# A change to a kernel

A Trainium2 kernel in raw Bass. Each change is traced through the code before it is run; then its result is given, and at the end why.

## The inputs

From the reference program:

~~~python
kernel_name = 'mk_decoder_postln_d4_seqx_r8_4b12df'
~~~

The reference program's inputs, by name, type and shape:

~~~text
x: float32 [32, 128, 128]
ctx_768: float32 [32, 128, 96]
mask_BxS_bf1: bool [32, 128]
mask_BxS2_bf1: bool [32, 128]
L0_attn_Wq: float32 [128, 128]
L0_attn_bq: float32 [128]
L0_attn_Wk: float32 [128, 128]
L0_attn_bk: float32 [128]
L0_attn_Wv: float32 [128, 128]
L0_attn_bv: float32 [128]
L0_attn_Wp: float32 [128, 128]
L0_attn_bp: float32 [128]
L0_attn_bias_table: float32 [249, 16]
L0_attn_temperature: float32 [1]
L0_xattn_Wq: float32 [128, 128]
L0_xattn_Wk: float32 [96, 128]
L0_xattn_Wv: float32 [96, 128]
L0_xattn_W_film_in: float32 [128, 256]
L0_xattn_b_film_in: float32 [256]
L0_xattn_W_film_out: float32 [128, 256]
L0_xattn_b_film_out: float32 [256]
L0_xattn_g_norm_in: float32 [128]
L0_xattn_b_norm_in: float32 [128]
L0_xattn_g_norm_out: float32 [128]
L0_xattn_b_norm_out: float32 [128]
L0_xattn_g_ffn: float32 [128]
L0_xattn_b_ffn: float32 [128]
L0_xattn_W1: float32 [128, 512]
L0_xattn_b1: float32 [512]
L0_xattn_W2: float32 [512, 128]
L0_xattn_b2: float32 [128]
L0_xattn_log_dt: float32 [128]
L0_xattn_A_re: float32 [128, 64]
L0_xattn_A_im: float32 [128, 64]
L0_xattn_C_re: float32 [128, 64]
L0_xattn_C_im: float32 [128, 64]
L0_xattn_D_skip: float32 [128]
L0_xattn_mod_gate: float32 []
L0_ffn_slot_init: float32 [64, 128]
L0_ffn_slot_scale: float32 [64, 1]
L0_ffn_w1: float32 [64, 256]
L0_ffn_b1: float32 [64]
L0_ffn_w2: float32 [64, 64]
L0_ffn_b2: float32 [64]
L0_ffn_gru_wih: float32 [384, 128]
L0_ffn_gru_whh: float32 [384, 128]
L0_ffn_gru_bih: float32 [384]
L0_ffn_gru_bhh: float32 [384]
L0_ffn_wv: float32 [128, 128]
L0_ffn_bv: float32 [128]
L0_ffn_wo: float32 [128, 128]
L0_ffn_bo: float32 [128]
L0_ffn_tau: float32 [1]
L1_attn_Wq: float32 [128, 128]
L1_attn_bq: float32 [128]
L1_attn_Wk: float32 [128, 128]
L1_attn_bk: float32 [128]
L1_attn_Wv: float32 [128, 128]
L1_attn_bv: float32 [128]
L1_attn_Wo: float32 [128, 128]
L1_attn_bo: float32 [128]
L1_xattn_Wq: float32 [128, 512]
L1_xattn_Wk: float32 [96, 512]
L1_xattn_Wv: float32 [96, 512]
L1_xattn_Wout: float32 [512, 128]
L1_xattn_bout: float32 [128]
L1_ffn_ln1_w: float32 [128]
L1_ffn_ln2_w: float32 [128]
L1_ffn_Wq: float32 [128, 128]
L1_ffn_Wk: float32 [128, 32]
L1_ffn_Wv: float32 [128, 32]
L1_ffn_Wo: float32 [128, 128]
L1_ffn_Wr: float32 [128, 8]
L1_ffn_Wg: float32 [8, 128, 256]
L1_ffn_Wu: float32 [8, 128, 256]
L1_ffn_Wd: float32 [8, 256, 128]
L2_attn_Wq: float32 [128, 128]
L2_attn_bq: float32 [128]
L2_attn_Wk: float32 [128, 128]
L2_attn_bk: float32 [128]
L2_attn_Wv: float32 [128, 128]
L2_attn_bv: float32 [128]
L2_attn_Wo: float32 [128, 128]
L2_attn_bo: float32 [128]
L2_xattn_Wq: float32 [128, 128]
L2_xattn_bq: float32 [128]
L2_xattn_Wk: float32 [96, 128]
L2_xattn_bk: float32 [128]
L2_xattn_Wv: float32 [96, 128]
L2_xattn_bv: float32 [128]
L2_xattn_W1: float32 [128, 256]
L2_xattn_b1: float32 [256]
L2_xattn_W2: float32 [256, 128]
L2_xattn_b2: float32 [128]
L2_ffn_We: float32 [8, 128, 128]
L2_ffn_be: float32 [8, 128]
L2_ffn_Wg: float32 [8, 128]
L2_ffn_bg: float32 [8]
L3_attn_W_qkv: float32 [128, 3072]
L3_attn_W_out: float32 [1024, 128]
L3_xattn_Wq: float32 [128, 128]
L3_xattn_bq: float32 [128]
L3_xattn_Wk: float32 [96, 128]
L3_xattn_bk: float32 [128]
L3_xattn_Wv: float32 [96, 128]
L3_xattn_bv: float32 [128]
L3_xattn_Wo: float32 [128, 128]
L3_xattn_bo: float32 [128]
L3_ffn_gate_w: float32 [8, 128]
L3_ffn_gate_b: float32 [8]
L3_ffn_expert_w: float32 [8, 128, 128]
L3_ffn_expert_b: float32 [8, 128]
~~~

## The kernel

This version passes the check below. Parts that the changes do not touch are left out, as marked.

~~~python
from contextlib import ExitStack
import numpy as np
import concourse.bass as bass
from concourse import mybir
ALU = mybir.AluOpType
ACT = mybir.ActivationFunctionType
AX = mybir.AxisListType
F32 = mybir.dt.float32
BF16 = mybir.dt.bfloat16
U8 = mybir.dt.uint8
U32 = mybir.dt.uint32
P = 128
# ... lines 13 to 16 left out
D64 = 64
NE = 8
# ... lines 19 to 33 left out
        self.nc, self.last, self.of = nc, {}, (0, "")
# ... lines 35 to 38 left out
        self.last, self.of = {}, (self.of[0] + 1, name)
    def one(self, name, per, steps):
        if name not in self.last:
            c = Count(self.nc.alloc_semaphore(name=f"{self.of[1]}{self.of[0]}_{name}"), 0, per)
        else:
            old, old_steps = self.last[name]
            c = Count(old.sem, old.base + old.per * old_steps, per)
        self.last[name] = (c, steps)
        return c
    def pair(self, name, per=1, steps=STEPS):
        return [self.one(f"{name}{s}", per, steps) for s in range(2)]
    def ring(self, name, n, per, steps=STEPS):
        return [self.one(f"{name}{r}", per, steps) for r in range(n)]
def rows(v):
    return np.broadcast_to(np.asarray(v).reshape(1, -1), (P, np.asarray(v).size))
def col(v):
    return np.asarray(v).reshape(-1, 1)
def head_mask():
    return (np.arange(P)[:, None] // D8 == np.arange(H16)[None, :]).astype(np.float32)
def chunks(w):
    c = w.shape[0] // P
    return w.reshape(c, P, w.shape[1]).transpose(1, 0, 2).reshape(P, -1)
def turned_rows(a, blocks):
    return np.roll(a, 32 * blocks, axis=0)
def spread64():
    p, j, m = np.arange(P)[:, None, None], np.arange(4)[None, :, None], np.arange(P)[None, None, :]
    return ((p % 32 == j) & (p // 32 % 2 == m // D64)).astype(np.float32).reshape(P, -1)
# ... lines 66 to 72 stand in the diff
        A.append((stage, name, np.asarray(a)))
    g = lambda n: np.asarray(I[n])
    put("const", "ident", np.eye(P, dtype=np.float32))
    put("const", "head_mask", head_mask())
    upper = np.where(np.arange(P)[None, :] > np.arange(P)[:, None], NEG, 0.0).astype(np.float32)
    put("const", "iota8", rows(np.tile(np.arange(NE, dtype=np.float32), NB)))
    put("const", "ones", np.ones((P, P), np.float32))
    inside = np.arange(P)[:, None]
    put("const", "mask4", (inside // D8 % 4 == np.arange(4)[None, :]).astype(np.float32))
    put("const", "sel4", (inside % 32 == np.arange(4)[None, :]).astype(np.float32))
    put("const", "ones4", rows(np.repeat(np.eye(4), D8, 1).reshape(-1)).astype(np.float32))
    put("const", "sums4", rows(np.tile(np.eye(4), (1, 8)).reshape(-1)).astype(np.float32))
    put("const", "causal", np.concatenate([upper, upper.T], 1))
    n = "L0_attn_"
    for w in ("Wq", "Wk", "Wv"):
        put(0, n + w, g(n + w))
    put(0, n + "Wo", g(n + "Wp"))
    put(0, n + "bq", col(g(n + "bq")))
    put(0, n + "bk", col(g(n + "bk")))
    put(0, n + "bv", col(g(n + "bv")))
    put(0, n + "bo", rows(g(n + "bp")))
    put(0, n + "temp", rows(g(n + "temperature")))
    rel = np.clip(np.arange(P)[:, None] - np.arange(P)[None, :] + P - 1, 0, g(n + "bias_table").shape[0] - 1)
    bias = g(n + "bias_table")[rel]
    bias_qk = bias.transpose(0, 2, 1).reshape(P, 4, -1)
    put(0, n + "bias_qk", np.concatenate([turned_rows(bias_qk[:, i], i) for i in range(4)], 1))
    put(0, n + "bias_kq", bias.transpose(1, 2, 0).reshape(P, -1))
    n = "L1_ffn_"
    kv = (np.arange(P) // (4 * D8)) * D8 + np.arange(P) % D8
    swap = np.arange(P) ^ (D8 // 2)
# ... lines 103 to 109 left out
    inv = (1.0 / 10000.0 ** (np.arange(0, D8, 2, dtype=np.float32) / np.float32(D8))).astype(np.float32)
    ang = (np.arange(P, dtype=np.float32)[None, :] * inv[np.arange(P) % (D8 // 2)][:, None]).astype(np.float32)
    sign = np.where(np.arange(P) % D8 < D8 // 2, -1.0, 1.0)[:, None]
    cos, sin = np.cos(ang).astype(np.float32), (sign * np.sin(ang)).astype(np.float32)
# ... lines 114 to 124 left out
    put(2, n + "bih", g(n + "gru_bih").reshape(3, P).T)
    put(2, n + "bhh", g(n + "gru_bhh").reshape(3, P).T)
# ... lines 127 to 144 left out
    put(1, n + "b1", g(n + "b1").reshape(4, P).T)
    put(1, n + "W2", chunks(g(n + "W2")))
    put(1, n + "b2", rows(g(n + "b2")))
    for w in ("log_dt", "D_skip"):
        put(1, n + w, col(g(n + w)))
    for w in ("A_re", "A_im", "C_re", "C_im"):
        put(1, n + w, g(n + w))
    put(1, n + "gate", rows(g(n + "mod_gate")))
    put(1, n + "flip", np.eye(P, dtype=np.float32)[::-1])
    n = "L1_attn_"
    put(3, n + "Wq", g(n + "Wq").T)
    put(3, n + "Wkv", np.concatenate([g(n + "Wk").T, g(n + "Wv").T], 1))
    put(3, n + "Wo", g(n + "Wo").T)
    put(3, n + "bq", col(g(n + "bq")))
    put(3, n + "bkv", rows(np.concatenate([g(n + "bk"), g(n + "bv")])))
    put(3, n + "bo", col(g(n + "bo")))
    pos = np.arange(NB, dtype=np.float32)[:, None]
    div = np.exp(np.arange(0, DM, 2, dtype=np.float32) * np.float32(-np.log(10000.0) / DM))
    pe = np.zeros((NB, DM), np.float32)
    pe[:, 0::2], pe[:, 1::2] = np.sin(pos * div), np.cos(pos * div)
    put(3, "positions", pe.T)
    blocks = np.kron(np.eye(DM // D16), np.ones((D16, D16))).astype(np.float32)
    heads = np.kron(np.eye(DM // D16), np.ones((D16, 1))).astype(np.float32)
    put(3, n + "blocks", np.concatenate([blocks, heads], 1))
    n = "L1_xattn_"
    for w in ("Wq", "Wk", "Wv"):
        put(4, n + w, g(n + w))
    put(4, n + "Wo", chunks(g(n + "Wout")))
# ... lines 173 to 178 stand in the diff
    put(5.5, n + "Wg", g(n + "Wg").transpose(1, 0, 2).reshape(DM, -1))
    put(5.5, n + "Wu", g(n + "Wu").transpose(1, 0, 2).reshape(DM, -1))
    put(5.5, n + "Wd", g(n + "Wd").reshape(NE, 2, P, DM).transpose(2, 0, 1, 3).reshape(P, -1))
    n = "L2_attn_"
    put(6, n + "Wq", g(n + "Wq"))
    put(6, n + "Wkv", np.concatenate([g(n + "Wk"), g(n + "Wv")], 1))
    put(6, n + "Wo", g(n + "Wo"))
    put(6, n + "bq", col(g(n + "bq")))
    put(6, n + "bkv", rows(np.concatenate([g(n + "bk"), g(n + "bv")])))
    put(6, n + "bo", rows(g(n + "bo")))
    put(6, n + "blocks", np.kron(np.eye(H16), np.full((D8, D8), 1.0 / (P * D8))).astype(np.float32))
    n = "L2_ffn_"
    put(8, n + "We", g(n + "We").transpose(2, 0, 1).reshape(DM, -1))
    be4 = np.zeros((4, NE, 4, DM), np.float32)
    for j in range(4):
        be4[j, :, j, :] = g(n + "be")
    put(8, n + "be4", be4.reshape(4 * NE, 4 * DM))
    put(8, n + "Wg", g(n + "Wg").T)
    put(8, n + "bg", rows(g(n + "bg")))
    n = "L3_ffn_"
    put(11, n + "gate_w", g(n + "gate_w").T)
    put(11, n + "gate_b", rows(g(n + "gate_b")))
    put(11, n + "expert_w", g(n + "expert_w").transpose(2, 0, 1).reshape(DM, -1))
    put(11, n + "expert_b", g(n + "expert_b").T)
    n = "L3_attn_"
    qkv = g(n + "W_qkv").reshape(DM, 3, -1)
    split = qkv.reshape(DM, 3, 4, 4, D64 // 2, 2).transpose(0, 1, 2, 5, 3, 4).reshape(DM, 3, -1)
# ... lines 206 to 209 left out
    freq = (1.0 / 10000.0 ** (np.arange(0, D64, 2) / D64)).astype(np.float32)
    ang = (np.arange(P, dtype=np.float32)[None, :] * freq[np.arange(P) % (D64 // 2)][:, None]).astype(np.float32)
    cos, sin = np.cos(ang).astype(np.float32), np.sin(ang).astype(np.float32)
# ... lines 213 to 221 left out
    put(7, n + "b1", g(n + "b1").reshape(2, P).T)
# ... lines 223 to 232 left out
class Kernel:
    def __init__(self, nc, ctx, table, pack, x, ctxT, masks, out):
# ... lines 235 to 251 left out
        self.psum = ctx.enter_context(nc.psum_tensor("psum", [P, 8, 512], F32))
        self.bank = [self.psum[:, i, :] for i in range(8)]
# ... lines 254 to 266 left out
    def sb(self, name, shape, dt):
        return self.ctx.enter_context(self.nc.sbuf_tensor(name, shape, dt))
    def w(self, name):
        stage, r, o, c = self.place[name]
        tile = self.consts if stage == "const" else self.weights[BUFFER[stage]]
        return tile[0:r, o:o + c]
# ... lines 273 to 280 left out
def load_stage(k):
    nc = k.nc
    with nc.Block() as block:
# ... lines 284 to 296 left out
        def _(dve):
# ... lines 298 to 301 left out
            for b0 in (0, D64):
# ... lines 303 to 359 left out
def attention8(k, stage, name, cross=False, bias=False, mlp=False, grouped=None, scale=D8 ** -0.5):
# ... lines 361 to 363 left out
    with ExitStack() as ctx:
        def sb(what, shape, dt=F32):
            return ctx.enter_context(nc.sbuf_tensor(f"{name}_{what}", shape, dt))
        def event(what):
            return sig.one(what, 1, 1).sem
# ... lines 369 to 378 left out
        rd = sb("rd", [P, 2 * P])
# ... lines 380 to 401 left out
        A, B, C, D = (k.bank[i] for i in range(4))
# ... lines 403 to 405 left out
        scores = [k.psum[:, 4 + 2 * u:6 + 2 * u, :] for u in range(2)]
# ... lines 407 to 417 left out
        pv_ps, rd_sb, o_sb = event("pv_ps"), event("rd_sb"), event("o_sb")
# ... lines 419 to 431 left out
        with nc.Block() as block:
# ... lines 433 to 536 left out
            def _(act):
# ... lines 538 to 558 left out
                def evict_v(p):
# ... lines 560 to 564 left out
                    for s in range(2):
                        last = nc.scalar.activation(
                            vz[:, p % 2, s, :, :, 0:D8],
                            C[:, P * s:P * s + P].rearrange("p (g i d) -> p g i d", i=4, d=D8), ACT.Copy)
# ... lines 569 to 585 left out
                def exponentials(n):
                    for u in range(2):
# ... lines 588 to 595 left out
                        nc.scalar.activation(unit, scores[u], ACT.Exp, scale=scale).then_inc(p_sb, 1)
# ... lines 597 to 640 left out
            def _(dve):
# ... lines 642 to 646 left out
                def maxima(n):
                    for u in range(2):
# ... lines 649 to 651 left out
                        nc.vector.tensor_reduce(
                            nm[:, n % 2, :].rearrange("p (g c) -> p g c", g=4)[:, 2 * u:2 * u + 2, 0:4],
                            scores[u].rearrange("p g (i q) -> p g i q", q=P),
                            AX.X, ALU.max, negate=True).then_inc(max_sb, 1)
                def add_bias(n):
                    for u in range(2):
# ... lines 658 to 660 left out
                        nc.vector.tensor_tensor(
                            pT[:, n % 2, 8 * u:8 * u + 8, :].rearrange("p (g i) q -> p g (i q)", g=2), scores[u],
                            k.w(name + "bias_kq")[:, 1024 * u:1024 * u + 1024].rearrange("p (g c) -> p g c", g=2),
                            ALU.add).then_inc(biased_sb, 1)
                def normalised(p):
                    dve.wait_ge(pv_ps, 2 * p + 2)
                    nc.vector.reciprocal(rd[:], D[:, 2 * P:4 * P]).then_inc(rd_sb, 1)
                    dve.wait_ge(rd_sb, p + 1)
                    if p >= 2:
                        dve.wait_ge((hid_ps if mlp else y_ps), p - 1)
                    nc.vector.tensor_tensor(oT[:, p % 2, :], D[:, 0:2 * P], rd[:], ALU.mult).then_inc(o_sb, 1)
                def residual(p):
# ... lines 673 to 678 left out
                    nc.vector.tensor_tensor(res[:, b], C[:, 2 * P:4 * P].rearrange("p (s d) -> p s d", s=2),
# ... lines 680 to 709 left out
                if bias:
# ... lines 711 to 713 left out
                    nc.vector.tensor_scalar(sc[:, 2:3], sc[:, 0:1], float(np.float32(np.sqrt(DM))), None,
                                            ALU.mult).then_inc(temp_sb, 1)
                    dve.wait_ge(temp_sb, 2)
                    nc.vector.reciprocal(sc[:, 1:2], sc[:, 2:3]).then_inc(temp_sb, 1)
# ... lines 718 to 762 left out
            def _(pe):
# ... lines 764 to 796 left out
                def project_v(p):
# ... lines 798 to 803 left out
                    for s in range(2):
                        last = nc.tensor.matmul(C[:, P * s:P * s + P], context(p)[:, P * s:P * s + P],
                                                k.w(name + "Wv"), start=True, stop=True)
                    last.then_inc(v_ps, 1)
                def spread(u, addend):
                    for j in range(4):
                        for g in (2 * u, 2 * u + 1):
                            i = (j + g) % 4
                            nc.tensor.matmul(k.bank[4 + g][32 * j:32 * j + 32, :],
                                             k.ident_bf[32 * i:32 * i + 32, 32 * i:32 * i + 32],
                                             addend[32 * i:32 * i + 32, g].rearrange("p h q -> p (h q)"), start=True,
                                             stop=False, skip_group_check=True)
                def score_roughly(n, halves):
# ... lines 817 to 819 left out
                    for u in halves:
                        if n >= 1:
                            pe.wait_ge(drained, 2 * n - 1 + u)
                        if bias:
                            spread(u, bias16[:].rearrange("p (g h q) -> p g h q", g=4, h=4))
                        if rope:
                            spread(u, masks[:, 0])
# ... lines 827 to 833 left out
                def score(n, turned_before):
                    b, s = n // 2 % 2, n % 2
                    pe.wait_ge(xT_sb, turned_before)
                    for u in range(2):
# ... lines 838 to 842 left out
                        if rope:
                            spread(u, masks[:, 1])
# ... lines 845 to 888 left out
                def project_out(p, projected):
# ... lines 890 to 893 left out
                    for s in range(2):
                        y = C[:, 2 * P + P * s:3 * P + P * s]
# ... lines 896 to 971 left out
def attention64_rope(k, stage, name, scale=D64 ** -0.5):
# ... lines 973 to 977 left out
    with ExitStack() as ctx:
        def sb(what, shape, dt=F32):
            return ctx.enter_context(nc.sbuf_tensor(f"{name}_{what}", shape, dt))
        def event(what):
            return sig.one(what, 1, 1).sem
# ... lines 983 to 986 left out
        v = sb("v", [P, 2, 2, H16 * D64])
# ... lines 988 to 991 left out
        rd = sb("rd", [P, P])
# ... lines 993 to 998 left out
        proj, A, C, ring = k.bank[0:2], k.bank[2], k.bank[3], k.bank[4:8]
# ... lines 1000 to 1002 left out
        scores = [k.psum[:, 4 + 2 * u:6 + 2 * u, :] for u in range(2)]
# ... lines 1004 to 1011 left out
        den_ps, rd_sb, over_ps = event("den_ps"), event("rd_sb"), event("over_ps")
# ... lines 1013 to 1018 left out
        with nc.Block() as block:
# ... lines 1020 to 1061 left out
            def _(act):
# ... lines 1063 to 1073 left out
                def evict_v(p, i):
                    act.wait_ge(v_ps, 4 * p + i + 1)
                    if p >= 2 and i == 0:
                        act.wait_ge(over_ps, 2 * p - 2)
# ... lines 1078 to 1087 left out
                def exponentials(n):
                    for u in range(2):
# ... lines 1090 to 1092 left out
                        nc.scalar.activation(pT[:, 2 * u:2 * u + 2].rearrange("p i j q -> p i (j q)"), scores[u], ACT.Exp,
                                             scale=scale).then_inc(p_sb, 1)
                def evict_over(n):
                    act.wait_ge(over_ps, n + 1)
# ... lines 1097 to 1107 left out
                for n in range(NB):
# ... lines 1109 to 1111 left out
                    first = 4 * (n % 2)
                    for u in range(first, first + 2 if p < LAST else 0):
                        cast(p + 1, u)
                    evict_over(n)
                    for u in range(first + 2, first + 4 if p < LAST else 0):
# ... lines 1117 to 1123 left out
            def _(dve):
# ... lines 1125 to 1132 left out
                def maxima(n):
                    for u in range(2):
# ... lines 1135 to 1137 left out
                        nc.vector.tensor_reduce(
                            nm[:, n % 2, :].rearrange("p (g c) -> p g c", g=4)[:, 2 * u:2 * u + 2, 0:4],
                            scores[u].rearrange("p g (j q) -> p g j q", q=P),
                            AX.X, ALU.max, negate=True).then_inc(max_sb, 1)
                def inverted(n):
                    dve.wait_ge(den_ps, n + 1)
                    if n >= 1:
                        dve.wait_ge(over_ps, n)
                    nc.vector.reciprocal(rd[:], C[:, 0:P]).then_inc(rd_sb, 1)
# ... lines 1147 to 1156 left out
                def residual(n):
# ... lines 1158 to 1161 left out
                    nc.vector.tensor_tensor(res[:, b, s, :], C[:, 2 * P:3 * P], k.X[:, n, :],
# ... lines 1163 to 1204 left out
            def _(pe):
# ... lines 1206 to 1288 left out
                def weigh(n):
# ... lines 1290 to 1293 left out
                    for e in range(2):
                        pe.wait_ge(p_sb, 2 * n + e + 1)
                        for c in range(e, H16 // 2, 2):
                            for h in (2 * c, 2 * c + 1):
                                nc.tensor.matmul(ring[e][64 * (h % 2):64 * (h % 2) + 64, P * (c // 2):P * (c // 2) + P],
                                                 v[:, p % 2, s, D64 * h:D64 * h + D64], pT[:, h % 4, h // 4, :],
                                                 start=True, stop=True, skip_group_check=True)
                    for j in range(J):
                        for i in range(4):
                            last = nc.tensor.matmul(C[32 * i:32 * i + 32, 0:P], sums4[:, 32 * j:32 * j + 32],
# ... lines 1304 to 1306 left out
                def spread(n):
                    pe.wait_ge(rd_sb, n + 1)
                    for j in range(J):
                        for e in range(2):
                            rows_e = slice(64 * e, 64 * e + 64)
                            last = nc.tensor.matmul(ring[2 + e][:, P * j:P * j + P], spread64[rows_e, j, :],
                                                    rd[rows_e, :], start=True, stop=True, skip_group_check=True)
                    last.then_inc(over_ps, 1)
                def project_out(n):
                    pe.wait_ge(o_sb, n + 1)
                    for c in range(H16 // 2):
                        last = nc.tensor.matmul(C[:, 2 * P:3 * P], oT[:, c, :], k.w(name + "Wo")[:, P * c:P * c + P],
# ... lines 1319 to 1329 left out
                for n in range(NB):
# ... lines 1331 to 1333 left out
                    if n % 2 == 0:
# ... lines 1335 to 1340 left out
                        spread(n)
# ... lines 1342 to 1348 left out
                    else:
# ... lines 1350 to 1354 left out
                        spread(n)
# ... lines 1356 to 1362 left out
                        if p + 2 <= LAST:
                            turn_x(p + 2)
def attention64_cross(k, stage, name, scale=D64 ** -0.5):
    k.sig.new_stage(name)
    nc, sig = k.nc, k.sig
    HEADS = 8
    C2 = HEADS // 2
    with ExitStack() as ctx:
        def sb(what, shape, dt=F32):
            return ctx.enter_context(nc.sbuf_tensor(f"{name}_{what}", shape, dt))
        def event(what):
            return sig.one(what, 1, 1).sem
        xT = sb("xT", [P, 2, 2 * P])
        qk = sb("qk", [P, 2, 2, C2, 2 * P])
        qk16 = sb("qk16", [P, 2, 2, C2, 2 * P], BF16)
        v = sb("v", [P, 2, 2, HEADS * D64])
        nm = sb("nm", [P, 2, P], BF16)
        nmT = sb("nmT", [P, 2, P], BF16)
        pT = sb("pT", [P, 2, 2, C2, P])
        rd = sb("rd", [P, P])
        over = sb("over", [P, C2 * P])
        oT = sb("oT", [P, 2, C2, P])
        xb = sb("xb", [P, 2, 2, DM])
        res = sb("res", [P, 2, 2, DM])
        st = sb("st", [P, 2, 2, 6])
        mv = sb("mv", [P, 2, 2, 2])
        rstd = sb("rstd", [P, 2, 2, 2])
# ... lines 1390 to 1396 stand in the diff
        zeroed = event("zeroed")
        xT_ps, xT_sb = event("xT_ps"), event("xT_sb")
        qk_ps, qk_sb, qk16_sb = event("qk_ps"), event("qk_sb"), event("qk16_sb")
        v_ps, v_sb = event("v_ps"), event("v_sb")
        rough_ps, max_sb = event("rough_ps"), event("max_sb")
        nmT_ps, nmT_sb = event("nmT_ps"), event("nmT_sb")
        exact_ps, p_sb = event("exact_ps"), event("p_sb")
        den_ps, rd_sb, over_ps = event("den_ps"), event("rd_sb"), event("over_ps")
        over_sb, o_sb = event("over_sb"), event("o_sb")
# ... lines 1406 to 1411 stand in the diff
                k.load_weights(sp, k.next_stage(stage))
            @block.gpsimd
            def _(pool):
                def with_bias(p):
                    if p >= 2:
                        pool.wait_ge(res_sb, 2 * p - 2)
                    nc.gpsimd.tensor_tensor(xb[:, p % 2], k.X[:, 2 * p:2 * p + 2, :],
                                            k.w(name + "bo").unsqueeze(1).to_broadcast([P, 2, DM]),
                                            ALU.add).then_inc(xb_sb, 1)
                def normed(p):
                    b = p % 2
                    pool.wait_ge(moments, 2 * p + 2)
                    nc.gpsimd.tensor_tensor(rstd[:, b, 0, :], mv[:, b, :, 1], k.eps[:], ALU.add).then_inc(var_eps, 1)
                    pool.wait_ge(var_eps, p + 1)
                    nc.gpsimd.tensor_tensor(rstd[:, b, 1, :], rstd[:, b, 0, :], k.neg_half[:],
                                            ALU.pow).then_inc(rstd_sb, 1)
                    pool.wait_ge(rstd_sb, p + 1)
                    for s in range(2):
                        last = nc.gpsimd.tensor_scalar(k.X[:, 2 * p + s, :], res[:, b, s, :], mv[:, b, s, 0:1],
                                                       rstd[:, b, 1, s:s + 1], ALU.subtract, ALU.mult)
                    last.then_inc(x_out, 1)
                nc.gpsimd.memset(nm[:], 0.0).then_inc(zeroed, 1)
                pool.wait_ge(k.loaded[stage], 16)
                with_bias(0)
                with_bias(1)
                for p in range(NB // 2):
                    normed(p)
                    if p + 2 <= LAST:
                        with_bias(p + 2)
            @block.scalar
            def _(act):
# ... lines 1443 to 1468 left out
                def exponentials(n):
# ... lines 1470 to 1472 left out
                    nc.scalar.activation(pT[:, n % 2].rearrange("p e c q -> p e (c q)"), scores[n % 2], ACT.Exp,
                                         scale=scale).then_inc(p_sb, 1)
                def evict_over(n):
                    act.wait_ge(over_ps, n + 1)
                    if n >= 1:
                        act.wait_ge(o_sb, n)
                    nc.scalar.activation(over[:], scores[n % 2][:, 1, :], ACT.Copy).then_inc(over_sb, 1)
# ... lines 1480 to 1483 left out
                for s in range(2):
                    evict_v(0, s)
                evict_x(1)
                for n in range(NB):
                    p = n // 2
                    evict_maxima(n)
                    exponentials(n)
                    if n % 2 == 0 and p < LAST:
                        for u in range(3):
                            evict_qk(p + 1, u)
                    if n % 2 == 1 and p < LAST:
                        for s in range(2):
                            evict_v(p + 1, s)
                    evict_over(n)
                    if n % 2 == 0 and p < LAST:
                        evict_qk(p + 1, 3)
                    if n % 2 == 1 and p + 2 <= LAST:
                        evict_x(p + 2)
            @block.vector
            def _(dve):
                def maxima(n):
                    dve.wait_ge(rough_ps, n + 1)
                    if n >= 2:
                        dve.wait_ge(nmT_ps, n - 1)
                    nc.vector.tensor_reduce(
                        nm[:, n % 2, :].rearrange("p (e c) -> p e c", e=2)[:, :, 0:C2],
                        scores[n % 2].rearrange("p e (c q) -> p e c q", q=P), AX.X, ALU.max,
# ... lines 1511 to 1519 stand in the diff
                        dve.wait_ge(y_ps, n - 1)
                    nc.vector.tensor_tensor(oT[:, n % 2].rearrange("p c q -> p (c q)"), scores[n % 2][:, 0, :], over[:],
                                            ALU.mult).then_inc(o_sb, 1)
                def residual(n):
                    b, s = n // 2 % 2, n % 2
                    dve.wait_ge(y_ps, n + 1)
                    dve.wait_ge(xb_sb, n // 2 + 1)
                    if n >= 4 and s == 0:
                        dve.wait_ge(x_out, n // 2 - 1)
                    nc.vector.tensor_tensor(res[:, b, s, :], C[:, 2 * P:3 * P], xb[:, b, s, :],
                                            ALU.add).then_inc(res_sb, 1)
                    dve.wait_ge(res_sb, n + 1)
                    nc.vector.bn_stats(st[:, b, s, :], res[:, b, s, :]).then_inc(halves, 1)
# ... lines 1533 to 1538 stand in the diff
                    if n + 1 < NB:
                        maxima(n + 1)
                    inverted(n)
                    weighted(n)
                    if n >= 1:
                        residual(n - 1)
                residual(NB - 1)
            @block.tensor
            def _(pe):
                def turn_x(p):
                    if p >= 1:
                        pe.wait_ge(xT_sb, p)
                    for s in range(2):
                        last = nc.tensor.transpose(A[:, P * s:P * s + P], k.X[:, 2 * p + s, :], ident)
                    last.then_inc(xT_ps, 1)
                def project(p, u):
                    pe.wait_ge(xT_sb, p + 1)
                    if u >= 2:
                        pe.wait_ge(qk_sb, 4 * p + u - 1)
                    elif p >= 1:
                        pe.wait_ge(v_sb, 2 * p + u - 1)
                    w = k.w(name + ("Wq" if u < 2 else "Wk"))
                    source = xT[:, p % 2, :] if u < 2 else k.ctxT[:, 2 * p:2 * p + 2, :].rearrange("p s q -> p (s q)")
                    for i in range(2):
                        c = 2 * (u % 2) + i
                        last = nc.tensor.matmul(proj[u % 2][:, 2 * P * i:2 * P * i + 2 * P], w[:, P * c:P * c + P],
                                                source, start=True, stop=True)
                    last.then_inc(qk_ps, 1)
# ... lines 1567 to 1570 left out
                def score_roughly(n):
# ... lines 1572 to 1575 left out
                    for c in range(C2):
                        for e, half in enumerate((EVEN, ODD)):
                            last = nc.tensor.matmul(scores[n % 2][:, e, P * c:P * c + P],
                                                    qk16[half, b, 0, c, P * s:P * s + P],
                                                    qk16[half, b, 1, c, P * s:P * s + P], start=True, stop=True,
                                                    skip_group_check=True)
                    last.then_inc(rough_ps, 1)
                def score(n):
# ... lines 1584 to 1591 left out
                    for c in range(C2):
                        for e, half in enumerate((EVEN, ODD)):
                            nc.tensor.matmul(scores[n % 2][:, e, P * c:P * c + P], qk[half, b, 1, c, P * s:P * s + P],
                                             qk[half, b, 0, c, P * s:P * s + P], start=c == 0, stop=False,
                                             skip_group_check=True)
                    pe.wait_ge(nmT_sb, n + 1)
                    for c in range(C2):
                        for e, half in enumerate((EVEN, ODD)):
                            last = nc.tensor.matmul(scores[n % 2][:, e, P * c:P * c + P], k.sel[half, c, :],
                                                    nmT[half, n % 2, :], start=False, stop=True, skip_group_check=True)
                    last.then_inc(exact_ps, 1)
                def weigh(n):
                    p, s = n // 2, n % 2
                    pe.wait_ge(p_sb, n + 1)
                    pe.wait_ge(v_sb, n + 1)
                    for c in range(C2):
                        for e, half in enumerate((EVEN, ODD)):
                            h = 2 * c + e
                            nc.tensor.matmul(scores[n % 2][half, 0, P * c:P * c + P],
                                             v[:, p % 2, s, D64 * h:D64 * h + D64], pT[:, n % 2, e, c, :], start=True,
                                             stop=True, skip_group_check=True)
                    if n >= 2:
                        pe.wait_ge(res_sb, n - 1)
                    for c in range(2):
                        for e in range(2):
                            for i in range(2):
                                g = 2 * e + i
                                last = nc.tensor.matmul(C[32 * g:32 * g + 32, 0:P], sums2[:, 32 * c:32 * c + 32],
                                                        pT[:, n % 2, e, 2 * i + c, :], start=c == 0, stop=c == 1,
                                                        skip_group_check=True)
                    last.then_inc(den_ps, 1)
# ... lines 1623 to 1629 stand in the diff
                    pe.wait_ge(o_sb, n + 1)
                    if n >= 1:
                        pe.wait_ge(res_sb, n)
                    for c in range(C2):
                        last = nc.tensor.matmul(C[:, 2 * P:3 * P], oT[:, n % 2, c, :], k.w(name + "Wo")[:, P * c:P * c + P],
                                                start=c == 0, stop=c == C2 - 1, skip_group_check=True)
# ... lines 1636 to 1641 stand in the diff
                for s in range(2):
                    project_v(0, s)
                turn_x(1)
                score_roughly(0)
                for n in range(NB):
                    p = n // 2
                    more = p < LAST
                    score(n)
                    if n + 1 < NB:
                        score_roughly(n + 1)
                    if more and n % 2 == 0:
                        project(p + 1, 0)
                        project(p + 1, 1)
                    elif more:
                        project_v(p + 1, 0)
                    weigh(n)
                    if more and n % 2 == 0:
# ... lines 1659 to 1669 stand in the diff
def attention_relu(k, stage, name):
    k.sig.new_stage(name)
    nc, sig = k.nc, k.sig
    UNITS = NB // 4
    with ExitStack() as ctx:
        def sb(what, shape, dt=F32):
            return ctx.enter_context(nc.sbuf_tensor(f"{name}_{what}", shape, dt))
        def event(what):
            return sig.one(what, 1, 1).sem
        xT, qT = sb("xT", [P, 2, 4 * P]), sb("qT", [P, 2, 4 * P])
        kv, kr = sb("kv", [P, 2, 4, 2 * DM]), sb("kr", [P, 2, 4, DM])
        kvm, aT = sb("kvm", [P, 4, DM]), sb("aT", [P, 4 * P])
        xb, r = sb("xb", [P, 2, 4, DM]), sb("r", [P, 2, 4, DM])
        st, mv = sb("st", [P, 4, 6]), sb("mv", [P, 2, 4, 2])
        rstd, shift = sb("rstd", [P, 2, 2, 4]), sb("shift", [P, 2, 4])
        XA, QY, KV, ST = k.bank[0:2], k.bank[2], k.bank[3:5], k.bank[5]
        AT, Y = k.bank[6], k.bank[7]
        xT_ps, xT_sb, q_ps, q_sb = event("xT_ps"), event("xT_sb"), event("q_ps"), event("q_sb")
        kv_ps, kv_sb, kr_sb = event("kv_ps"), event("kv_sb"), event("kr_sb")
        state_ps, state_sb, aT_ps, aT_sb = event("state_ps"), event("state_sb"), event("aT_ps"), event("aT_sb")
        y_ps, xb_sb, res_sb = event("y_ps"), event("xb_sb"), event("res_sb")
        halves, moments, var_eps, rstd_sb, shift_sb, x_out = (
            event(n) for n in ("ln_halves", "ln_moments", "ln_var_eps", "ln_rstd", "ln_shift", "x_out"))
        with nc.Block() as block:
            @block.sync
            def _(sp):
                sp.wait_ge(y_ps, UNITS)
                k.load_weights(sp, k.next_stage(stage))
# ... lines 1698 to 1873 left out
def attention_linear(k, stage, name):
# ... lines 1875 to 1878 left out
    with ExitStack() as ctx:
        def sb(what, shape, dt=F32):
            return ctx.enter_context(nc.sbuf_tensor(f"{name}_{what}", shape, dt))
        def event(what):
            return sig.one(what, 1, 1).sem
# ... lines 1884 to 1906 left out
        with nc.Block() as block:
# ... lines 1908 to 1988 left out
            def _(dve):
# ... lines 1990 to 2017 left out
                def inverse(g):
                    dve.wait_ge(den_sb, g + 1)
                    nc.vector.reciprocal(rden[:, g % 2, :], den[:, g % 2, :]).then_inc(rden_sb, 1)
# ... lines 2021 to 2142 left out
def film_conv(k, stage, name):
# ... lines 2144 to 2151 left out
    with ExitStack() as outer:
# ... lines 2153 to 2158 left out
        with ExitStack() as mid:
# ... lines 2160 to 2165 left out
            with ExitStack() as ctx:
                def sb(what, shape, dt=F32):
                    return ctx.enter_context(nc.sbuf_tensor(f"{name}_{what}", shape, dt))
                mask_keys = sb("mask_keys", [NB // 4, 4 * P], U8)
                part = [sb(f"part{i}", [3, 4 * DM], BF16) for i in range(3)]
# ... lines 2171 to 2195 left out
                with nc.Block() as block:
# ... lines 2197 to 2212 left out
                    def _(dve):
# ... lines 2214 to 2240 left out
                        link(nc.vector.reciprocal(inv[:], nim[:]))
# ... lines 2242 to 2244 left out
                        link(nc.vector.tensor_copy(part[0][:], fb))
                        link(tt(over[0][:], fb, part[0][:], ALU.subtract))
                        link(nc.vector.tensor_copy(part[1][:], over[0][:]))
                        link(tt(over[1][:], over[0][:], part[1][:], ALU.subtract))
                        link(nc.vector.tensor_copy(part[2][:], over[1][:]))
                        pick = lambda i: k.w("ident")[0:3, i:i + 1]
                        link(ts(over[0][:], part[0][:], pick(0), None, ALU.mult))
                        link(stt(out=over[1][:], in0=part[1][:], scalar=pick(1), in1=over[0][:], op0=ALU.mult, op1=ALU.add))
                        stt(out=film_rows[:], in0=part[2][:], scalar=pick(2), in1=over[1][:], op0=ALU.mult, op1=ALU.add)
# ... lines 2254 to 2300 left out
            with ExitStack() as ctx:
                def sb(what, shape, dt=F32):
                    return ctx.enter_context(nc.sbuf_tensor(f"{name}_front_{what}", shape, dt))
                def event(what):
                    return sig.one("front_" + what, 1, 1).sem
# ... lines 2306 to 2331 left out
                with nc.Block() as block:
# ... lines 2333 to 2467 left out
                    def _(dve):
# ... lines 2469 to 2519 left out
                        def inverse(u):
                            dve.wait_ge(den_sb, u + 1)
                            nc.vector.reciprocal(den[:, 1], den[:, 0]).then_inc(rden_sb, 1)
# ... lines 2523 to 2548 left out
                    def _(pe):
# ... lines 2550 to 2564 left out
                        def scores(u):
# ... lines 2566 to 2627 left out
                        scores(0)
                        for u in range(UNITS + 1):
                            if u + 1 < UNITS:
                                front(u + 1)
                                if u == 0:
                                    scores(1)
                            if u >= 1:
                                back(u - 1)
                                if u + 1 < UNITS:
                                    scores(u + 1)
# ... lines 2638 to 2679 left out
            def sb(what, shape, dt=F32):
                return ctx.enter_context(nc.sbuf_tensor(f"{name}_back_{what}", shape, dt))
            def event(what):
                return sig.one("back_" + what, 1, 1).sem
# ... lines 2684 to 2908 left out
def slots(k, stage, name):
# ... lines 2910 to 2912 left out
    with ExitStack() as ctx:
        def sb(what, shape, dt=F32):
            return ctx.enter_context(nc.sbuf_tensor(f"{name}_{what}", shape, dt))
        def event(what):
            return sig.one(what, 1, 1).sem
# ... lines 2918 to 2954 left out
        with nc.Block() as block:
# ... lines 2956 to 3090 left out
            def _(dve):
# ... lines 3092 to 3102 left out
                link(nc.vector.reciprocal(tau[:, 1:2], tau[:, 0:1]))
# ... lines 3104 to 3149 left out
                def total(u):
# ... lines 3151 to 3153 left out
                    nc.vector.reciprocal(den[:, u % 2, 1, :], den[:, u % 2, 0, :]).then_inc(rden_sb, 1)
                def slot_mean(u):
# ... lines 3156 to 3158 left out
                    nc.vector.reciprocal(ws[:, 1, :], ws[:, 0, :]).then_inc(rw_sb, 1)
# ... lines 3160 to 3240 left out
            def _(pe):
# ... lines 3242 to 3278 left out
                def gather(u):
# ... lines 3280 to 3283 left out
                    for c in range(2):
                        for s in range(2):
                            out = IN2[D64 * s:D64 * s + D64, c, :]
# ... lines 3287 to 3328 left out
                def spread(u):
                    pe.wait_ge(svo_sb, u + 1)
                    pe.wait_ge(alT_sb, u + 1)
                    if u >= 1:
                        pe.wait_ge(res_sb, u)
                    for c in range(2):
                        for s in range(2):
                            half = slice(D64 * s, D64 * s + D64)
                            last = nc.tensor.matmul(Y[:, s, P * c:P * c + P], alT[half, u % 2, c, :], svo[half, c, :],
                                                    start=True, stop=True)
                    last.then_inc(y_ps, 1)
                gather(0)
                for v in range(UNITS):
# ... lines 3342 to 3345 left out
                    spread(v)
# ... lines 3347 to 3350 left out
        def sb(what, shape, dt=F32):
            return ctx.enter_context(nc.sbuf_tensor(f"{name}_r_{what}", shape, dt))
# ... lines 3353 to 3364 left out
        bank = lambda s, i: k.bank[4 * s + i]
# ... lines 3366 to 3419 left out
def top2(k, name, L, W):
    k.sig.new_stage(name)
    nc, sig = k.nc, k.sig
    with ExitStack() as ctx:
        def sb(what, shape, dt=F32):
            return ctx.enter_context(nc.sbuf_tensor(f"{name}_t_{what}", shape, dt))
# ... lines 3426 to 3434 left out
        with nc.Block() as block:
# ... lines 3436 to 3440 left out
            def _(dve):
# ... lines 3442 to 3461 left out
                link(nc.vector.reciprocal(e[:, 3, :], e[:, 2, :]))
                link(nc.vector.tensor_tensor(W[:], W[:], wide(e[:, 3, :]), ALU.mult))
def weighted_sum_pool(k, pool, t, s, prod, half, quarter, moe, prod_sb, steps, moe_sb):
    nc = k.nc
    pool.wait_ge(prod_sb[s].sem, prod_sb[s].at(t, 2))
    nc.gpsimd.tensor_tensor(half[:, s], prod[:, s, 0:4, :], prod[:, s, 4:8, :], ALU.add).then_inc(steps[s].sem, 1)
    pool.wait_ge(steps[s].sem, steps[s].at(t, 1))
    nc.gpsimd.tensor_tensor(quarter[:, s], half[:, s, 0:2, :], half[:, s, 2:4, :], ALU.add).then_inc(steps[s].sem, 1)
# ... lines 3470 to 3472 left out
def experts_gated(k, stage, name, M):
# ... lines 3474 to 3476 left out
    with ExitStack() as ctx:
        def sb(what, shape, dt=F32):
            return ctx.enter_context(nc.sbuf_tensor(f"{name}_e_{what}", shape, dt))
        def event(what):
            return sig.one(what, 1, 1).sem
# ... lines 3482 to 3489 left out
        half, quarter = sb("half", [P, 2, 4, DM]), sb("quarter", [P, 2, 2, DM])
# ... lines 3491 to 3503 left out
        scaled_sb, both_sb, inv_sb, W_sb = event("scaled_sb"), event("both_sb"), event("inv_sb"), event("W_sb")
# ... lines 3505 to 3511 left out
        with nc.Block() as block:
# ... lines 3513 to 3516 left out
            def _(pool):
                def expert_sums(p):
                    for s in range(2):
                        i = 2 * p + s
                        pool.wait_ge(prod_sb, 4 * p + 3 + s)
                        nc.gpsimd.tensor_tensor(half[:, s], prod[:, s, 0:4, :], prod[:, s, 4:8, :],
                                                ALU.add).then_inc(half_sb, 1)
                        pool.wait_ge(half_sb, i + 1)
                        nc.gpsimd.tensor_tensor(quarter[:, s], half[:, s, 0:2, :], half[:, s, 2:4, :],
# ... lines 3526 to 3589 left out
            def _(dve):
# ... lines 3591 to 3663 left out
                def weights(h):
                    Wh = W[:, HALF * h:HALF * h + HALF, :]
                    dve.wait_ge(den_sb, h + 1)
                    nc.vector.reciprocal(e01[:, 3, :], e01[:, 2, :]).then_inc(inv_sb, 1)
# ... lines 3668 to 3673 left out
                    dve.wait_ge(inv_sb, h + 1)
# ... lines 3675 to 3757 left out
def experts_linear(k, stage, name):
# ... lines 3759 to 3761 left out
    with ExitStack() as ctx:
        def sb(what, shape, dt=F32):
            return ctx.enter_context(nc.sbuf_tensor(f"{name}_{what}", shape, dt))
        def event(what):
            return sig.one(what, 1, 1).sem
# ... lines 3767 to 3771 left out
        prod, half = sb("prod", [P, 3, NE, DM]), sb("half", [P, 2, 4, DM])
        quarter = sb("quarter", [P, 2, 2, 4, DM])
        part, r = sb("part", [P, 4, DM]), sb("r", [P, 2, 4, DM])
        st, mv = sb("st", [P, 4, 6]), sb("mv", [P, 2, 4, 2])
        rstd, shift = sb("rstd", [P, 2, 2, 4]), sb("shift", [P, 2, 4])
        XA, LG, B, WT = k.bank[0:2], k.bank[2:4], k.bank[0], k.bank[1]
# ... lines 3778 to 3781 left out
        scaled_sb, both_sb, inv_sb, W_sb = event("scaled_sb"), event("both_sb"), event("inv_sb"), event("W_sb")
# ... lines 3783 to 3788 left out
        with nc.Block() as block:
# ... lines 3790 to 3793 left out
            def _(pool):
                def expert_sums(u, j):
                    i = 4 * u + j
                    pool.wait_ge(prod_sb, 2 * i + 2)
                    nc.gpsimd.tensor_tensor(half[:, i % 2], prod[:, i % 3, 0:4, :], prod[:, i % 3, 4:8, :],
# ... lines 3799 to 3802 left out
                    nc.gpsimd.tensor_tensor(quarter[:, u % 2, :, j, :], half[:, i % 2, 0:2, :], half[:, i % 2, 2:4, :],
# ... lines 3804 to 3853 left out
            def _(dve):
                def top_two(h):
# ... lines 3856 to 3876 left out
                    nc.vector.reciprocal(e[:, 3, :], e[:, 2, :]).then_inc(inv_sb, 1)
# ... lines 3878 to 3883 left out
                    dve.wait_ge(inv_sb, h + 1)
# ... lines 3885 to 3895 left out
                def residual(u):
                    dve.wait_ge(b_ps, u + 1)
                    dve.wait_ge(quarter_sb, 4 * u + 4)
                    nc.vector.tensor_tensor(part[:], B.rearrange("p (j d) -> p j d", j=4), quarter[:, u % 2, 0],
# ... lines 3900 to 3903 left out
                    nc.vector.tensor_tensor(r[:, u % 2], part[:], quarter[:, u % 2, 1], ALU.add).then_inc(res_sb, 1)
# ... lines 3905 to 3987 left out
def experts_gelu(k, stage, name):
# ... lines 3989 to 3991 left out
    with ExitStack() as ctx:
        def sb(what, shape, dt=F32):
            return ctx.enter_context(nc.sbuf_tensor(f"{name}_{what}", shape, dt))
        def event(what):
            return sig.one(what, 1, 1).sem
# ... lines 3997 to 4001 left out
        prod, half = sb("prod", [P, 4, 4, P]), sb("half", [P, 4, 4, P])
# ... lines 4003 to 4011 left out
        den_sb, inv_sb, gate_sb, diag_sb, G_ps, G_sb = (
            event(n) for n in ("den_sb", "inv_sb", "gate_sb", "diag_sb", "G_ps", "G_sb"))
# ... lines 4014 to 4018 left out
        with nc.Block() as block:
# ... lines 4020 to 4023 left out
            def _(pool):
                def add_pair(m):
# ... lines 4026 to 4028 left out
                    nc.gpsimd.tensor_tensor(half[:, m % 4], prod[:, 2 * m % 4], prod[:, (2 * m + 1) % 4],
                                            ALU.add).then_inc(half_sb, 1)
                def add_four(w):
# ... lines 4032 to 4035 left out
                    nc.gpsimd.tensor_tensor(quarter[:, u % 2, c], half[:, 2 * w % 4], half[:, (2 * w + 1) % 4],
# ... lines 4037 to 4082 left out
            def _(dve):
# ... lines 4084 to 4087 left out
                def gates():
# ... lines 4089 to 4104 left out
                    nc.vector.reciprocal(den[:, 1:2], den[:, 0:1]).then_inc(inv_sb, 1)
                    dve.wait_ge(inv_sb, 1)
# ... lines 4107 to 4236 left out
def kernel(**inputs):
    import concourse.bacc as bacc
    from concourse.bass_utils import run_bass_kernel_spmd
    parts = host_pack(inputs)
    table = [(s, n, a.shape[0], a.shape[1]) for s, n, a in parts]
    cols = [np.concatenate([a, np.zeros((P - a.shape[0], a.shape[1]), a.dtype)], 0) if a.shape[0] < P else a
            for _, _, a in parts]
    arrays = {
# ... lines 4245 to 4248 left out
        "mask_keys": np.ascontiguousarray(np.broadcast_to(
            np.asarray(inputs["mask_BxS2_bf1"]).view(np.uint8).reshape(1, NB, P), (P, NB, P))),
# ... lines 4251 to 4258 left out
~~~

## The check

Each version is built for the chip and then run in the instruction-level simulator with its race detector on. The run must end, and the outputs must be finite and agree with the reference within bounds. A version can fail by a data race, a semaphore race, a deadlock, NaN or inf, wrong values, a read of memory that it has not written, or a refusal by the build. The simulator fills memory that was never written with NaN and refuses most reads of bytes that still belong to an earlier tile.

## Change 1, to the kernel above

~~~diff
--- before.py
+++ after.py
@@ -66,7 +66,11 @@
 def spread2():
     p, c, m = np.arange(P)[:, None, None], np.arange(4)[None, :, None], np.arange(P)[None, None, :]
     half = m // D64
-    return (p == D64 * half + 32 * (c // 2) + c % 2).astype(np.float32).reshape(P, -1)
+    first = D64 * half + 32 * (c // 2) + c % 2
+    return ((p == first) | (p == first + 2) | (p == first + 4)).astype(np.float32).reshape(P, -1)
+def part_of_row():
+    part = np.arange(P) % 32 // 2
+    return np.stack([np.where(part == 0, 0.0, -1.0), np.where(part == 2, -1.0, 0.0)], 1).astype(np.float32)
 def host_pack(I):
     A = []
     def put(stage, name, a):
@@ -173,6 +177,7 @@
     put(4, n + "bo", rows(g(n + "bout")))
     put(4, n + "sums2", rows(np.tile(np.eye(2), (1, 16)).reshape(-1)).astype(np.float32))
     put(4, n + "spread2", spread2())
+    put(4, n + "part_of_row", part_of_row())
     n = "L1_ffn_"
     put(5.5, n + "ln2_w", rows(g(n + "ln2_w")))
     put(5.5, n + "Wr", g(n + "Wr"))
@@ -1390,7 +1395,10 @@
         proj, A, C = k.bank[0:2], k.bank[2], k.bank[3]
         ident = k.w("ident")
         sums2 = k.w(name + "sums2")
-        spread2 = k.w(name + "spread2")
+        spread16 = sb("spread16", [P, C2 * P], BF16)
+        hi, himid, parts = sb("hi", [P, P], BF16), sb("himid", [P, P], BF16), sb("parts", [P, 2, P], BF16)
+        less_hi, less_mid = sb("less_hi", [P, P]), sb("less_mid", [P, P])
+        not_hi, is_lo = k.w(name + "part_of_row")[:, 0:1], k.w(name + "part_of_row")[:, 1:2]
         scores = [k.psum[:, 4 + 2 * r:6 + 2 * r, :] for r in range(2)]
         LAST = NB // 2 - 1
         EVEN, ODD = slice(0, 64), slice(64, 128)
@@ -1406,6 +1414,8 @@
         xb_sb, y_ps, res_sb = event("xb_sb"), event("y_ps"), event("res_sb")
         halves, moments = event("ln_halves"), event("ln_moments")
         var_eps, rstd_sb, x_out = event("ln_var_eps"), event("ln_rstd"), event("x_out")
+        inv_sb, hi_sb, less_hi_sb, himid_sb, less_mid_sb, spread16_sb = (
+            event(n) for n in ("inv_sb", "hi_sb", "less_hi_sb", "himid_sb", "less_mid_sb", "spread16_sb"))
         with nc.Block() as block:
             @block.sync
             def _(sp):
@@ -1511,9 +1521,21 @@
                         negate=True).then_inc(max_sb, 1)
                 def inverted(n):
                     dve.wait_ge(den_ps, n + 1)
-                    if n >= 1:
-                        dve.wait_ge(over_ps, n)
-                    nc.vector.reciprocal(rd[:], C[:, 0:P]).then_inc(rd_sb, 1)
+                    nc.vector.reciprocal(rd[:], C[:, 0:P]).then_inc(inv_sb, 1)
+                    dve.wait_ge(inv_sb, n + 1)
+                    nc.vector.tensor_copy(hi[:], rd[:]).then_inc(hi_sb, 1)
+                    dve.wait_ge(hi_sb, n + 1)
+                    nc.vector.scalar_tensor_tensor(out=less_hi[:], in0=hi[:], scalar=not_hi, in1=rd[:], op0=ALU.mult,
+                                                   op1=ALU.add).then_inc(less_hi_sb, 1)
+                    dve.wait_ge(less_hi_sb, n + 1)
+                    nc.vector.tensor_copy(himid[:], less_hi[:]).then_inc(himid_sb, 1)
+                    dve.wait_ge(himid_sb, n + 1)
+                    nc.vector.scalar_tensor_tensor(out=less_mid[:], in0=himid[:], scalar=is_lo, in1=less_hi[:],
+                                                   op0=ALU.mult, op1=ALU.add).then_inc(less_mid_sb, 1)
+                    dve.wait_ge(less_mid_sb, n + 1)
+                    if n >= 2:
+                        dve.wait_ge(over_ps, n - 1)
+                    nc.vector.tensor_copy(parts[:, n % 2, :], less_mid[:]).then_inc(rd_sb, 1)
                 def weighted(n):
                     dve.wait_ge(over_sb, n + 1)
                     if n >= 2:
@@ -1533,6 +1555,7 @@
                     dve.wait_ge(halves, n + 1)
                     nc.vector.bn_aggr(mv[:, b, s, :], st[:, b, s, :]).then_inc(moments, 1)
                 dve.wait_ge(k.loaded[stage], 16)
+                nc.vector.tensor_copy(spread16[:], k.w(name + "spread2")).then_inc(spread16_sb, 1)
                 dve.wait_ge(zeroed, 1)
                 maxima(0)
                 for n in range(NB):
@@ -1623,7 +1646,7 @@
                 def spread(n):
                     pe.wait_ge(rd_sb, n + 1)
                     for c in range(C2):
-                        last = nc.tensor.matmul(scores[n % 2][:, 1, P * c:P * c + P], spread2[:, P * c:P * c + P], rd[:],
+                        last = nc.tensor.matmul(scores[n % 2][:, 1, P * c:P * c + P], spread16[:, P * c:P * c + P], parts[:, n % 2, :],
                                                 start=True, stop=True, skip_group_check=True)
                     last.then_inc(over_ps, 1)
                 def project_out(n):
@@ -1636,6 +1659,7 @@
                     last.then_inc(y_ps, 1)
                 pe.wait_ge(k.loaded[stage], 16)
                 pe.wait_ge(k.ctx_loaded, 16)
+                pe.wait_ge(spread16_sb, 1)
                 turn_x(0)
                 for u in range(4):
                     project(0, u)
@@ -1659,11 +1683,11 @@
                         project(p + 1, 2)
                     elif more:
                         project_v(p + 1, 1)
-                    spread(n)
                     if more and n % 2 == 0:
                         project(p + 1, 3)
                     if n >= 1:
                         project_out(n - 1)
+                    spread(n)
                     if n % 2 == 1 and p + 2 <= LAST:
                         turn_x(p + 2)
                 project_out(NB - 1)
~~~

### Trace

1. The diff, hunk by hunk.
   - `spread2()` sets three ones per column (rows `first`, `first + 2`, `first + 4`). `part_of_row()` is new, [128, 2] fp32.
   - `put(4, n + "part_of_row", ...)` adds 2 columns to the stage 4 weights.
   - SBUF: `spread16` [128, 512] bf16, `hi`, `himid` [128, 128] bf16, `parts` [128, 2, 128] bf16, `less_hi`, `less_mid` [128, 128] fp32; operands `not_hi`, `is_lo`.
   - Six new semaphores.
   - `inverted(n)` becomes a six-instruction chain on VectorE. The wait `over_ps >= n` is removed, and `over_ps >= n - 1` stands before the `parts` write.
   - VectorE writes `spread16` once; TensorE waits for `spread16_sb` once.
   - `spread(n)` multiplies bf16 `spread16` by `parts[:, n % 2, :]`.
   - `spread(n)` moves from before to after `project_out(n - 1)` in the TensorE loop.

2. Arithmetic of the split. `sums2` is `eye(2)` tiled, so block c has ones in columns m with m % 2 == c. Row 32g + m of `C[:, 0:P]` therefore holds the sum for e = g // 2 and chunk 2·(g % 2) + m % 2, repeated 16 times per quadrant. Rows 0 and 1 are part 0, rows 2 and 3 part 1, rows 4 and 5 part 2.
   Part 0 has scalars 0 and 0: `less_hi = rd`, `less_mid = rd`, `parts = bf16(rd)`. Part 1 has -1 and 0: `less_mid = rd - hi`, rounded to mid. Part 2 has -1 and -1: `less_mid = rd - hi - mid`, rounded to lo. For half 1, c = 3 the column has ones at 64 + 32 + 1 = 97, 99 and 101, which are the three parts of one head pair. The matmul sums them in fp32. The values hold.

3. New names and operands. `not_hi` and `is_lo` are [128, 1] fp32 columns from the stage 4 table; VectorE waits `k.loaded[stage]` before its first use. `spread16` is written after that wait, increments `spread16_sb`, and TensorE waits for it before `turn_x(0)`. That copy waits on nothing from TensorE, so no cycle forms there. Both matmul operands are bf16 in SBUF and the output is fp32 PSUM. The two inputs of each `scalar_tensor_tensor` and its scalar all start at partition 0. Growth is 1024 + 256 + 256 + 512 + 512 + 512 = 3072 bytes per partition; the total cannot be formed from the printed lines.

4. Is any temporary overwritten early? `rd`, `hi`, `less_hi` and `himid` have their last readers waited on inside the chain (`less_hi_sb`, `less_mid_sb`). `less_mid` is last read by the `parts` copy, which increments `rd_sb`. The next write is in `inverted(n + 1)`, after `weighted(n)` waited `over_sb >= n + 1`, which needs `over_ps >= n + 1`, which needs `rd_sb >= n + 1`. `parts` has two slots: at n = 2 slot 0 waits `over_ps >= 1`, the end of `spread(0)`. These close.

5. Does the move create a cycle? Take n = 2 (p = 1, more). TensorE runs `weigh(2)`, `project(2, 2)`, `project(2, 3)`, `project_out(1)`, `spread(2)`. `project(2, 3)` waits `qk_sb >= 10`, that is units 0 and 1 of pair 2, which ScalarE issues before `evict_over(2)`. `project_out(1)` waits `o_sb >= 2` from `weighted(1)` and `res_sb >= 1` from `residual(0)`, both in VectorE's iteration 1. None needs `spread(2)`. No deadlock appears.

6. What did the old place of `spread(n)` order? Its first line is `pe.wait_ge(rd_sb, n + 1)`, and `rd_sb` was then incremented by the reciprocal that reads `C[:, 0:P]`. So TensorE could not begin `project_out(n - 1)` until that read had completed. `project_out` writes `C[:, 2 * P:3 * P]`. C is `k.bank[3]`, 512 fp32 columns, one 2 KiB bank; columns 0..127 and 256..383 are different bytes of the same bank, over all 128 partitions.

7. Does anything else now order them? The waits in `project_out(n - 1)` are `o_sb >= n` and, for n >= 2, `res_sb >= n - 1`. At n = NB - 1 there is no further projection: `weigh(NB - 1)` ends with `last.then_inc(den_ps, 1)`, then `project_out(NB - 2)` follows. It waits `o_sb >= NB - 1`, from `weighted(NB - 2)`, and `res_sb >= NB - 2`, from `residual(NB - 3)`. VectorE issued both in iteration NB - 2, before `inverted(NB - 1)`. So the waits say nothing of `inv_sb` or `rd_sb` at NB.
   Meanwhile `den_ps >= NB` releases `nc.vector.reciprocal(rd[:], C[:, 0:P])`. TensorE may write bank 3 through `project_out(NB - 2)` while VectorE reads bank 3. The Trainium skill, on its PSUM page, says that a TensorE write and a VectorE read in one bank and quadrant at once are a collision even at disjoint columns, and that the hardware does not arbitrate.

8. Could an earlier trip be protected? At n = 1, `project_v(p + 1, 1)` stands between; its waits are left out. At n = 2, `project(2, 2)` and `project(2, 3)` wait only on `xT_sb` and `qk_sb`, which ScalarE's evictions raise (those bodies are partly left out). For the last trip no such call exists, so nothing left out can supply the edge between `den_ps` and `project_out`.

9. Does the opposite direction hold? `weigh(n + 1)` rewrites `C[:, 0:P]` after `spread(n)` waited `rd_sb >= n + 1`, so the reciprocal is done. `weigh(n)` also waits `res_sb >= n - 1` before writing columns 0..127, although `residual` reads columns 256..383: an ordering by bank, not by bytes. The moved `spread` writes `scores[n % 2][:, 1, :]`, whose exponentials finished at `p_sb >= n + 1` in `weigh(n)`. These places close.

10. Weighing. Values, temporaries, semaphores and operands hold. One fault remains: `project_out(n - 1)` writing bank 3 is no longer ordered with `reciprocal` of trip n reading bank 3, certain to be unordered on the last trip, where the two are released almost together. The forecast is a PSUM bank conflict reported as a data race. What uncertainty remains is whether the detector flags two accesses to one bank at disjoint columns.

Verdict before the run: it fails with a data race (chance of passing: 12 in 100).

### Result

The version failed with a data race.

~~~text
PsumBankConflict: PSUM bank conflict (core 0): DVE READ(psum) and the earlier PE WRITE(psum) both use PSUM bank 3, partitions 0-31, and nothing orders them: the earlier instruction is PE instruction #4078 and engine DVE is only synchronized with PE instructions through #4073.
Prior Instruction I-14631 :  PE Matmult out=[dt.float32@psum_set+1792:[[4096, 128], [1, 128]]] in=[dt.float32@weights0_set+1920:[[6656, 128], [1, 128]], dt.float32@L1_xattn__oT_set+384:[[1024, 128], [1, 128]]] start_tensor_calc=False stop_tensor_calc=True tile_size=(128, 128) tile_position=(0, 0)  update:S[L1_xattn_5_y_ps]++1
Current Instruction I-13649 : DVE Reciprocal wait:S[L1_xattn_5_den_ps]>=2 out=[dt.float32@L1_xattn__rd_set:[[128, 128], [1, 128]]] in=[dt.float32@psum_set+1536:[[4096, 128], [1, 128]]]  update:S[L1_xattn_5_inv_sb]++1
~~~

## Trying a fix

Steps 6 to 8 already found this fault. `den_ps` >= 2 marks `inverted(1)`; `oT` offset 384 is slot 0, chunk 3, so PE #4078 belongs to `project_out(0)`. DVE knows PE only through #4073. The call needs the reciprocal finished first, as `inv_sb` >= n + 1 reports.

~~~diff
--- before.py
+++ after.py
@@ -1687,4 +1687,5 @@
                         project(p + 1, 3)
                     if n >= 1:
+                        pe.wait_ge(inv_sb, n + 1)
                         project_out(n - 1)
                     spread(n)
~~~

Each in-loop `project_out(n - 1)` now follows the bank 3 read of trip n, while the later bfloat16 steps remain free to overlap it. That reciprocal needs only `den_ps` from the preceding `weigh(n)` and older work, so no cycle forms. VectorE waits on each `inv_sb` increment before the next, so the count is ordered too. A fault in left-out lines or in the numerics, hidden by the first stop, remains a small risk. Chance of passing: 90 in 100.

The patched version passed the check.

The run confirms that the added wait removes the conflict and that the first stop hid no other fault that this check finds; the patched version was not run on a chip. It cures the fault by ordering the bank 3 write behind the reciprocal alone. That overlap is given up, but `spread(n)` keeps its new place, and the later five steps of the split may still overlap `project_out(n - 1)`. `project_out(NB - 1)` after the loop needs no such wait, because `spread(NB - 1)` ahead of it already waits for `rd_sb` >= NB.

## Why change 1 failed

The rule is exclusion by bank and quadrant: the Trainium skill's PSUM page says that TensorE and VectorE must not touch one PSUM bank and quadrant at once, even at different columns. Before the change, `spread(n)` stood ahead of `project_out(n - 1)`, and its `rd_sb` wait was a wait on the reciprocal itself.

On a chip. If the accesses overlap, a chip would be harmed too: the skill page says that the hardware does not arbitrate, raises an error, and colliding reads mostly return wrong data.

The trace in hindsight. Steps 6 and 7 decided it, and they hold. One detail of step 2 is false, without harm to its conclusion: rows 97, 99 and 101 hold the three parts of one head's reciprocal (`h = 2 * c + e` = 7), not of a head pair. Step 8 could not see the left-out body of `project_v` for n = 1 and so argued from the last trip; the message shows n = 1 already unprotected. It also settles step 10's doubt: the checker flags one bank at disjoint columns. The patched version's pass settles, for the simulator, the value, deadlock and space questions of steps 2 to 5.

To carry over. When a block holding a semaphore wait is moved past a matmul, check whether that wait was also keeping the matmul's write off a PSUM bank and quadrant that another engine is still reading or writing, even at other columns.
